# A change to a kernel

A Trainium2 kernel in Tile. Each change is traced through the code before it is run; then its result is given, and at the end why.

## The reference

~~~python
import numpy as np
import jax
import jax.numpy as jnp
def _softmax(x, axis=-1):
    return jax.nn.softmax(x, axis=axis)
def _gelu(x):
    return jax.nn.gelu(x, approximate=True)
def _silu(x):
    return jax.nn.silu(x)
def _sigmoid(x):
    return jax.nn.sigmoid(x)
def _layernorm(x, axis=-1, eps=1e-05):
    m = jnp.mean(x, axis=axis, keepdims=True)
    v = jnp.var(x, axis=axis, keepdims=True)
    return (x - m) / jnp.sqrt(v + eps)
def _scatter_add(tgt, idx, src, axis=0):
    return tgt.at[idx].add(src)
def _segment_sum(src, seg, n):
    return jax.ops.segment_sum(src, seg, n)
kernel_name = 'mk_xattn_seq_d1_seqx_r4_088bf2'
def setup_inputs(seed: int=0):
    np.random.seed(seed)
    _w = jnp.asarray
    def _rec_inputs():
        import jax
        import jax.numpy as jnp
        _rk = jax.random.key(seed)
        x = -0.000719 + 1.001 * jax.random.normal(jax.random.fold_in(_rk, 1), (8, 112, 320), jnp.float32)
        _lenS = 112 - jax.random.randint(jax.random.fold_in(_rk, 7), (8,), 0, max(1, 112 // 4) + 1, jnp.int32)
        _lenS2 = 375 - jax.random.randint(jax.random.fold_in(_rk, 8), (8,), 0, max(1, 375 // 4) + 1, jnp.int32)
        _ctx_2048P = jax.random.normal(jax.random.fold_in(_rk, 11), (8, 16, 512), jnp.float32)
        _ctx_2048c = jax.random.dirichlet(jax.random.fold_in(_rk, 511), 0.3 * jnp.ones((16,), jnp.float32), (8, 375))
        _ctx_2048t = jnp.einsum('bsk,bkd->bsd', _ctx_2048c, _ctx_2048P)
        _ctx_2048t = _ctx_2048t * jax.lax.rsqrt(jnp.mean(jnp.square(_ctx_2048t)) + 1e-12) * 0.953939
        ctx_2048 = 0.00257118 + 0.99863 * (_ctx_2048t + 0.3 * jax.random.normal(jax.random.fold_in(_rk, 611), (8, 375, 512), jnp.float32))
        fside_S_0 = jax.random.uniform(jax.random.fold_in(_rk, 12), (112,), jnp.float32, 0.0, 0.999706)
        return (x, ctx_2048, fside_S_0)
    x, ctx_2048, fside_S_0 = _rec_inputs()
    def _L0_xattn_setup():
        import jax, jax.numpy as jnp
        import numpy as np
        HEADS = 20
        NUM_TOKENS = 4
        IP_SCALE = 1.0
        SEM_SCALE = 0.5
        RESCALE = 1.0
        EPS = 1e-12
        def _l2norm(x, axis=-1):
            n = jnp.sqrt(jnp.sum(x * x, axis=axis, keepdims=True))
            return x / jnp.maximum(n, EPS)
        key = jax.random.key(seed)
        ks = jax.random.split(key, 10)
        B, S, C = (2, 256, 320)
        T, E = (81, 512)
        inp = {'hidden_states': jax.random.normal(ks[0], (B, S, C), jnp.float32), 'encoder_hidden_states': jax.random.normal(ks[1], (B, T, E), jnp.float32), 'spatial_mask': jax.random.uniform(ks[2], (S,), jnp.float32), 'W_q': jax.random.normal(ks[3], (C, C), jnp.float32) * C ** (-0.5), 'W_k': jax.random.normal(ks[4], (E, C), jnp.float32) * E ** (-0.5), 'W_v': jax.random.normal(ks[5], (E, C), jnp.float32) * E ** (-0.5), 'W_k_ip': jax.random.normal(ks[6], (E, C), jnp.float32) * E ** (-0.5), 'W_v_ip': jax.random.normal(ks[7], (E, C), jnp.float32) * E ** (-0.5), 'W_out': jax.random.normal(ks[8], (C, C), jnp.float32) * C ** (-0.5), 'b_out': jnp.zeros((C,), jnp.float32)}
        return inp
    _L0_xattn_all = _L0_xattn_setup()
    _L0_xattn_in = {k: v for k, v in _L0_xattn_all.items() if k in ('W_q', 'W_k', 'W_v', 'W_k_ip', 'W_v_ip', 'W_out', 'b_out')}
    del _L0_xattn_all
    return {'x': x, 'ctx_2048': ctx_2048, 'fside_S_0': fside_S_0, 'L0_xattn_W_q': _L0_xattn_in['W_q'], 'L0_xattn_W_k': _L0_xattn_in['W_k'], 'L0_xattn_W_v': _L0_xattn_in['W_v'], 'L0_xattn_W_k_ip': _L0_xattn_in['W_k_ip'], 'L0_xattn_W_v_ip': _L0_xattn_in['W_v_ip'], 'L0_xattn_W_out': _L0_xattn_in['W_out'], 'L0_xattn_b_out': _L0_xattn_in['b_out']}
def reference(x, ctx_2048, fside_S_0, L0_xattn_W_q, L0_xattn_W_k, L0_xattn_W_v, L0_xattn_W_k_ip, L0_xattn_W_v_ip, L0_xattn_W_out, L0_xattn_b_out):
    import jax
    import jax.numpy as jnp
    def _L0_xattn_ref(hidden_states, encoder_hidden_states, spatial_mask, W_q, W_k, W_v, W_k_ip, W_v_ip, W_out, b_out):
        import jax, jax.numpy as jnp
        import numpy as np
        HEADS = 20
        NUM_TOKENS = 4
        IP_SCALE = 1.0
        SEM_SCALE = 0.5
        RESCALE = 1.0
        EPS = 1e-12
        def _l2norm(x, axis=-1):
            n = jnp.sqrt(jnp.sum(x * x, axis=axis, keepdims=True))
            return x / jnp.maximum(n, EPS)
        B, S, C = hidden_states.shape
        H = HEADS
        Dh = C // H
        attn_scale = Dh ** (-0.5)
        residual = hidden_states
        text_ehs = encoder_hidden_states[:, :-NUM_TOKENS]
        ip_ehs = encoder_hidden_states[:, -NUM_TOKENS:]
        def heads(x):
            return x.reshape(B, -1, H, Dh).transpose(0, 2, 1, 3)
        q = heads(hidden_states @ W_q)
        k_t = heads(text_ehs @ W_k)
        v_t = heads(text_ehs @ W_v)
        scores_t = jnp.einsum('bhsd,bhtd->bhst', q, k_t) * attn_scale
        probs_t = jax.nn.softmax(scores_t, axis=-1)
        text_out = jnp.einsum('bhst,bhtd->bhsd', probs_t, v_t)
        text_out = text_out.transpose(0, 2, 1, 3).reshape(B, S, C)
        k_ip = heads(ip_ehs @ W_k_ip)
        v_ip = heads(ip_ehs @ W_v_ip)
        attn_scores = jnp.einsum('bhsd,bhnd->bhsn', q, k_ip) * attn_scale
        qsem = jnp.einsum('bhst,bte->bhse', probs_t, text_ehs)
        qsem = _l2norm(qsem)
        ip_n = _l2norm(ip_ehs)
        sem = jnp.einsum('bhse,bne->bhsn', qsem, ip_n)
        sem = jax.lax.stop_gradient(sem)
        fused = attn_scores + SEM_SCALE * sem
        probs_ip = jax.nn.softmax(fused, axis=-1)
        probs_ip = probs_ip * spatial_mask[None, None, :, None]
        ip_out = jnp.einsum('bhsn,bhnd->bhsd', probs_ip, v_ip)
        ip_out = ip_out.transpose(0, 2, 1, 3).reshape(B, S, C)
        out = text_out + IP_SCALE * ip_out
        out = out @ W_out + b_out
        out = out + residual
        return out / RESCALE
    x = _L0_xattn_ref(x, ctx_2048, fside_S_0, L0_xattn_W_q, L0_xattn_W_k, L0_xattn_W_v, L0_xattn_W_k_ip, L0_xattn_W_v_ip, L0_xattn_W_out, L0_xattn_b_out)
    return x
_drawn_inputs = setup_inputs
def setup_inputs(seed=0):
    import zlib
    import numpy as np
    out = dict(_drawn_inputs(seed))
    spreads = {'L0_xattn_b_out': (0.0, 0.1)}
    factors = {}
    for name, (base, spread) in spreads.items():
        noise = np.random.default_rng([zlib.crc32(name.encode()), seed]).standard_normal(out[name].shape)
        drawn = base * np.exp(spread * noise) if base else spread * noise
        out[name] = jnp.asarray(drawn.astype(out[name].dtype))
    for name, factor in factors.items():
        out[name] = (out[name] * factor).astype(out[name].dtype)
    return out
~~~

## The kernel

This version passes the check below. Parts that the changes do not touch are left out, as marked.

~~~python
from contextlib import ExitStack
import concourse.bass as bass
import concourse.tile as tile
from concourse import mybir
from concourse.masks import make_identity
from concourse._compat import with_exitstack
F32 = mybir.dt.float32
AF = mybir.ActivationFunctionType
ALU = mybir.AluOpType
AX = mybir.AxisListType
HEADS = 20
NIP = 4
# ... lines 13 to 29 left out
):
    nc = tc.nc
    P = 128
    B, S, C = x.shape
    T, E = ehs.shape[1:]
    H = HEADS
    D = C // H
    TT = T - NIP
    NT = (T + P - 1) // P
    TP = NT * P
    NE = E // P
    HC = P // D
    NC = (C + P - 1) // P
    CP = NC * P
    FULL = C // P
    REST = C - FULL * P
    RG = 32
    HN = H * NIP
    KH = (TT + 1) // 2
    VW = NIP + 1 + D
    UW = TT + VW
    UV = UW - D
    SCALE = D ** -0.5
    N = B * NIP
    LEAD = 2
    GROUP = 4
    NG = H // GROUP
    BLK = TP // RG
    QN = P // RG
# ... lines 59 to 61 left out
    UCOL = QN * GW
    assert (H, D, NC, NT, P) == (20, 16, 3, 3, 128) and RG == 2 * D
    DEAL = ((0, 1, 2, 3), (3, 1, 2, 0), (2, 3, 0, 1))
    def dealt(b, c):
        return DEAL[c] if b > 0 else DEAL[0]
    groups = [[i * HC + 2 * a + r for a in range(GROUP)] for i in range(2) for r in range(2)]
    groups.append([2 * HC + 2 * (a % 2) + a // 2 for a in range(GROUP)])
    const = ctx.enter_context(tc.tile_pool(name="const", bufs=1))
    io = ctx.enter_context(tc.tile_pool(name="io", bufs=2))
    work = ctx.enter_context(tc.tile_pool(name="work", bufs=2))
    small = ctx.enter_context(tc.tile_pool(name="small", bufs=3))
    dram = ctx.enter_context(tc.tile_pool(name="dram", bufs=2, space=bass.MemoryType.DRAM))
    ps_qd = ctx.enter_context(tc.tile_pool(name="ps_qd", bufs=4, space=bass.MemoryType.PSUM))
    ps_sc = ctx.enter_context(tc.tile_pool(name="ps_sc", bufs=2, space=bass.MemoryType.PSUM))
    ps_mm = ctx.enter_context(tc.tile_pool(name="ps_mm", bufs=2, space=bass.MemoryType.PSUM))
    turn = []
    pools = {"mm": ps_mm, "sc": ps_sc, "qd": ps_qd}
    def bank(name, spare=False):
        tag = turn.pop(0) if turn else "sc" if spare else "mm"
        return pools[tag].tile([P, 512], F32, tag=tag, name=name)
    engines = {mybir.EngineType.PE, mybir.EngineType.SP, mybir.EngineType.DVE}
# ... lines 83 to 89 stand in the diff
    wk_sb = const.tile([P, NE, C], F32, tag="wk_sb", name="wk_sb")
    wv_sb = const.tile([P, NE, C], F32, tag="wv_sb", name="wv_sb")
    wip = work.tile([P, UCOL], F32, tag="u", name="wip")
    wkip_sb = wip[:, : NE * C].rearrange("p (e f) -> p e f", f=C)
    wvip_sb = wip[:, NE * C : 2 * NE * C].rearrange("p (e f) -> p e f", f=C)
# ... lines 95 to 100 stand in the diff
    bias_sb = const.tile([S, C], F32, tag="bias_sb", name="bias_sb")
    def load_channels(eng, t, w):
        eng.dma_start(t[:, :FULL, :C], w[: FULL * P, :].rearrange("(i p) f -> p i f", p=P))
        eng.dma_start(t[:REST, FULL, :C], w[FULL * P :, :])
    def load_embed(eng, t, w):
        eng.dma_start(t[:, :, :C], w.rearrange("(p e) f -> p e f", e=NE))
    def chunk(t, e):
        return t.rearrange("t (p e) -> t e p", e=NE)[:, e, :]
    def load_ctx(b):
        ct = io.tile([P, NT, E], F32, tag="ct", name=f"ct_{b}")
        if b > 0:
            v = ct.rearrange("p c e -> p (c e)").rearrange("p (j f) -> p j f", f=P)
            full = TT // RG
            nc.gpsimd.memset(v[:, full, :], 0.0)
            for a in range(QN):
# ... lines 116 to 119 left out
            for a in range(QN):
                nc.sync.dma_start(
                    v[a * RG : a * RG + TT - full * RG, full, :],
                    ehs[b, full * RG : TT, a * P : (a + 1) * P],
# ... lines 124 to 133 left out
    nc.scalar.dma_start(ip_sb, ehs[:, TT:, :])
    wv_in = work.tile([P, BLK, P], F32, tag="xgT", name="wv_in")
    wv_in = wv_in.rearrange("p j k -> p (j k)")[:, : NE * C].rearrange("p (e f) -> p e f", f=C)
    load_embed(nc.sync, wv_in, w_v)
    pairs = [[0]] + [list(range(b, min(b + 2, B))) for b in range(1, B, 2)]
    def blocks_of(bs):
        t0, n = bs[0] * S, -(-len(bs) * S // RG)
        return min(t0, B * S - n * RG), n
    def load_turned(eng, bs):
        t0, n = blocks_of(bs)
        rows = x.rearrange("b s c -> (b s) c")[t0 : t0 + n * RG, :]
        for q in range(QN):
# ... lines 146 to 149 left out
    ident = const.tile([P, P], F32, tag="ident", name="ident")
    make_identity(nc, ident)
    nc.gpsimd.memset(x_in[:, :, XW:], 0.0)
    nc.gpsimd.memset(wq_sb[:, FULL, :], 0.0)
    load_turned(nc.sync, pairs[0])
    load_embed(nc.sync, wk_sb, w_k)
    loaded[1] = load_ctx(1)
    def load_query_weights(eng, quadrants):
        for q in quadrants:
            w = w_q[q * XW : (q + 1) * XW, :]
            own = slice(q * RG, (q + 1) * RG)
            eng.dma_start(
                wq_sb[own, :FULL, :C], w[: FULL * RG, :].rearrange("(i c) f -> c i f", c=RG)
            )
            last = XW - FULL * RG
            eng.dma_start(wq_sb[q * RG : q * RG + last, FULL, :C], w[FULL * RG :, :])
    half = const.tile([P, NT, P], F32, tag="half", name="half")
    def halves(c):
        nc.gpsimd.memset(half[:, c, :], 1.0)
        for p, q in enumerate(DEAL[c]):
            nc.gpsimd.memset(half[p * RG : (p + 1) * RG, c, q * RG : (q + 1) * RG], 0.5)
    halves(0)
    hmask = const.tile([P, HC], F32, tag="hmask", name="hmask")
    nc.vector.tensor_reduce(
        hmask, ident.rearrange("p (h d) -> p h d", d=D), AX.X, ALU.add
    )
    nc.vector.tensor_scalar_mul(hmask, hmask, SCALE)
    emask = const.tile([P, 2], F32, tag="emask", name="emask")
# ... lines 178 to 192 left out
        attn_ring.append(const.tile([S, CP], F32, tag=f"attn_{i}", name=f"attn_{i}"))
    def more_constants():
        halves(1)
        halves(2)
        nc.gpsimd.memset(wo_sb[REST:, FULL, :], 0.0)
        for at in attn_ring:
            nc.gpsimd.memset(at[:, C:], 0.0)
    ipT = const.tile([P, NE, N], F32, tag="ipT", name="ipT")
    ipnT = const.tile([P, NE, N], F32, tag="ipnT", name="ipnT")
    kip = const.tile([P, NC, N], F32, tag="kip", name="kip")
    kipb = const.tile([P, NC, HC, NIP], F32, tag="kipb", name="kipb")
    vipd = dram.tile([N, C], F32, tag="vipd", name="vipd", bufs=1)
    vipx = dram.tile([H, NIP, C], F32, tag="vipx", name="vipx", bufs=1)
    def order_values():
        wv_by = wv_sb[:, :, :C].rearrange("p e (a g d) -> p e a g d", g=NG, d=D)
        for i in range(FULL):
# ... lines 209 to 212 left out
        last = wv_in[:, :, FULL * P :].rearrange("p e (u v d) -> p e u v d", v=2, d=D)
        for v in range(2):
            nc.vector.tensor_copy(wv_by[:, :, 2 * v : 2 * v + 2, 2 * FULL, :], last[:, :, :, v, :])
    parts = [slice(n * C // 2, (n + 1) * C // 2) for n in range(2)]
    def normalised_prompts():
        sq = early[:, 1]
        ss = small.tile([N, 1], F32, tag="ipss", name="ipss", bufs=1)
        nc.vector.tensor_tensor_reduce(
            out=sq, in0=ip_sb, in1=ip_sb, scale=1.0, scalar=0.0, op0=ALU.mult, op1=ALU.add,
# ... lines 222 to 224 left out
        rn = small.tile([N, 1], F32, tag="iprn", name="iprn", bufs=1)
# ... lines 226 to 229 left out
        yield
        for src, dst, n in ((ipn, ipnT, "n"), (ip_sb, ipT, "r")):
            ps = bank(f"ps_ipT{n}", spare=n == "r")
            for e in range(NE):
# ... lines 234 to 236 left out
            nc.vector.tensor_copy(
                dst, ps[:, : NE * N].rearrange("p (e n) -> p e n", n=N)
            )
            yield
    def prompt_projections():
        ps = bank("ps_kv")
        for e in range(NE):
            for i, w in enumerate((wkip_sb, wvip_sb)):
                for n, part in enumerate(parts):
                    m = 2 * i + n
                    nc.tensor.matmul(
# ... lines 248 to 251 left out
                        stop=(e == NE - 1),
                    )
        kv = work.tile([P, CP], F32, tag="vip", name="kv", bufs=1)
        nc.scalar.copy(kv[:N, parts[0]], ps[:N, : C // 2])
        nc.scalar.copy(kv[:N, parts[1]], ps[N : 2 * N, : C // 2])
        nc.scalar.copy(kv[2 * N :, : C // 2], ps[2 * N :, : C // 2])
        nc.gpsimd.tensor_copy(kv[:N, C:], kv[:N, FULL * P : C])
        yield
        ps = bank("ps_kipT")
# ... lines 261 to 264 left out
        nc.scalar.copy(kip, ps[:, : NC * N].rearrange("p (i n) -> p i n", n=N))
        for i in range(NC):
            nc.gpsimd.tensor_tensor(
                kipb[:, i],
                kip[:, i, :NIP].unsqueeze(1).to_broadcast([P, HC, NIP]),
                hmask.unsqueeze(2).to_broadcast([P, HC, NIP]),
                ALU.mult,
            )
        yield
        for n, part in enumerate(parts):
# ... lines 275 to 282 stand in the diff
        t0, n = blocks_of(bs)
        if bs[0] not in inputs_turned:
            inputs_turned[bs[0]] = work.tile(
                [P, NC, 2 * S], F32, tag="xT", name=f"xT_{bs[0]}", bufs=1
            )
        xT = inputs_turned[bs[0]]
        nc.vector.transpose(
            xT[:, i0:i1, : n * RG].rearrange("p i (j r) -> p j i r", r=RG),
            x_in[:, :n, i0 * RG : i1 * RG].rearrange("p j (i c) -> p j i c", c=RG),
        )
    def project_queries(bs):
        n = len(bs)
        at = bs[0] * S - blocks_of(bs)[0]
        xT = inputs_turned.pop(bs[0])[:, :, at : at + n * S]
        qm = work.tile([P, NC, 2, 2 * S], F32, tag="qm", name=f"qm_{bs[0]}", bufs=2)
        qT = const.tile([P, NC, S], F32, tag="qT", name="qT") if bs[0] == 0 else None
        for j, b in enumerate(bs):
            queries[b] = (qT, qm, j)
        for i in range(NC):
            ps = bank(f"ps_q_{bs[0]}_{i}")
            if i == FULL and bs[0] > 0 and n > 1:
                w = n * S // 2
                for j in range(NC):
                    for h in range(2):
                        nc.tensor.matmul(
                            ps[h * REST : (h + 1) * REST, :w],
                            wq_sb[:, j, FULL * P : C],
# ... lines 310 to 313 left out
                for h in range(2):
                    own = slice(h * REST, (h + 1) * REST)
# ... lines 316 to 321 left out
                yield
# ... lines 323 to 335 left out
            if qT is not None:
                nc.scalar.copy(qT[:, i, :], ps[:, :S])
            yield
    st = {}
    def load_next(b):
        if 2 <= b < B:
            loaded[b] = load_ctx(b)
    def begin(b):
        s = st[b] = dict(ct=loaded.pop(b))
        s["ctxT"] = work.tile([P, NE, TP], F32, tag="ctxT", name=f"ctxT_{b}")
        if b == 0:
            nc.gpsimd.memset(s["ctxT"][:, :, T:], 0.0)
        s["kT"] = work.tile([P, NC, T], F32, tag="kT", name=f"kT_{b}")
        s["vd"] = dram.tile([TP, C], F32, tag="vd", name=f"vd_{b}")
        s["u"] = work.tile([P, UCOL], F32, tag="u", name=f"u_{b}")
        s["vr"] = work.tile([P, BLK, NG, D], F32, tag="vr", name=f"vr_{b}")
        s["ipl"] = work.tile([S, H, NIP], F32, tag="ipl", name=f"ipl_{b}")
        s["ss"] = work.tile([S, H], F32, tag="ss", name=f"ss_{b}")
        s["pvs"] = work.tile([S, H, VW], F32, tag="pvs", name=f"pvs_{b}")
        if b < B - 1:
            s["vip"] = work.tile([S, NIP, H, D], F32, tag="vipb", name=f"vip_{b}")
    def region(b, c):
        u = st[b]["u"].rearrange("p (q w) -> p q w", w=GW)
# ... lines 359 to 363 left out
    def transposed_context(b):
        begin(b)
        s = st[b]
        ct, ctxT = s["ct"], s["ctxT"]
# ... lines 368 to 378 left out
        for c in range(NT):
            rows = min(P, TT - c * P)
            ps = bank(f"ps_c_{b}_{c}")
            for e in range(NE):
# ... lines 383 to 387 left out
            o = ctxT[:, :, c * P : c * P + rows]
# ... lines 389 to 391 left out
            else:
                nc.scalar.copy(o, i)
            yield
    def awake(n, end=False):
        ps = bank(f"ps_w_{n}", spare=not end)
        for _ in range(n):
            nc.tensor.matmul(ps[:, :P], ident, ident, start=True, stop=True)
    def first_gram():
        ctxT = st[0]["ctxT"]
        banks = []
        for c in range(NT):
            banks.append(ps_qd.tile([P, 512], F32, tag="qd", name=f"ps_g_0_{c}"))
            if c == NT - 1:
                nc.gpsimd.tensor_copy(ctxT[:, :, TT:T], ipnT[:, :, :NIP])
                load_query_weights(nc.gpsimd, range(1, QN))
            c0, c1 = c * P, min(c * P + P, T)
            for r in range(c + 1):
                for e in range(NE):
                    nc.tensor.matmul(
                        banks[r][:, c0 - r * P : c1 - r * P],
                        ctxT[:, e, r * P : (r + 1) * P],
                        ctxT[:, e, c0:c1],
                        start=(e == 0),
                        stop=(e == NE - 1),
# ... lines 416 to 418 left out
                yield
    def doubled(ps, c, h, deal=()):
        t0 = c * P
        k = min(P, TT - t0)
        g = ug[:, GCOL[c] : GCOL[c] + T - t0]
        common = (QN - 1) * RG if deal else 0
        nc.scalar.mul(g[:, common:], ps[:, common : T - t0], 2.0)
        for p, q in enumerate(deal):
            if q < QN - 1:
                own = slice(p * RG, (p + 1) * RG)
# ... lines 429 to 432 left out
    def gram(b):
        ctxT = st[b]["ctxT"]
        for c in range(NT):
            t0 = c * P
            ps = bank(f"ps_g_{b}_{c}")
            for e in range(NE):
                for p, q in enumerate(DEAL[c]):
                    s0 = q * RG if e > 0 or left_out(b, c) else 0
                    nc.tensor.matmul(
                        ps[p * RG : (p + 1) * RG, s0 : T - t0],
                        ctxT[:, e, t0 + q * RG : t0 + (q + 1) * RG],
                        ctxT[:, e, t0 + s0 : T],
                        start=(e == 0),
                        stop=(e == NE - 1),
                    )
            doubled(ps, c, c, DEAL[c] if left_out(b, c) else ())
            yield
    def gram_to_groups(b, blocks, eng=nc.sync):
        for q in blocks:
            for a in range(GROUP):
                eng.dma_start(
                    st[b]["u"][a * RG : (a + 1) * RG, q * GW : (q + 1) * GW],
                    ug[q * RG : (q + 1) * RG, :],
                )
    def prompt_keys(b):
        nc.gpsimd.tensor_copy(st[b]["kT"][:, :, TT:], kip[:, :, b * NIP : (b + 1) * NIP])
    def keys(b):
# ... lines 460 to 466 stand in the diff
                    ps[:, :TT],
                    wk_sb[:, e, i * P : (i + 1) * P],
                    s["ctxT"][:, e, :TT],
                    start=(e == 0),
                    stop=(e == NE - 1),
                )
            nc.scalar.copy(s["kT"][:, i, :TT], ps[:, :TT])
            yield
        last_keys(b, bank(f"ps_k_{b}_{FULL}", spare=0 < b < B - 1))
        yield
    def last_keys(b, ps):
        s = st[b]
        for e in range(NE):
            for n in range(2):
                nc.tensor.matmul(
                    ps[n * REST : (n + 1) * REST, : min((n + 1) * KH, TT) - n * KH],
                    wk_sb[:, e, FULL * P :],
                    s["ctxT"][:, e, n * KH : min((n + 1) * KH, TT)],
                    start=(e == 0),
                    stop=(e == NE - 1),
                )
        for n in range(2):
            t = slice(n * KH, min((n + 1) * KH, TT))
            for m in range(2):
                nc.scalar.copy(
                    s["kT"][m * REST : (m + 1) * REST, FULL, t],
                    ps[n * REST : (n + 1) * REST, : t.stop - t.start],
                )
    def values(b):
        s = st[b]
        s["vext"] = work.tile([P, NT, C], F32, tag="vext", name=f"vext_{b}", bufs=1)
        ctxT, vext = s["ctxT"], s["vext"]
        if b > 1 and b % 2 == 0:
            two_chunks(b)
# ... lines 501 to 514 stand in the diff
            two_chunks(b)
# ... lines 516 to 536 stand in the diff
        nc.gpsimd.tensor_tensor(s4, a12, s2, ALU.subtract)
# ... lines 538 to 552 stand in the diff
            ps = bank(f"ps_vs_{b}")
# ... lines 554 to 561 stand in the diff
        times(s1, t1, p5)
        times(s3, t3, p7)
        plus(p7, p7, p6)
        plus(c22, p7, p5)
        plus(p5, p5, p6)
        times(a12, b21, c11)
        plus(c11, c11, p1)
        times(s4, b22, c12)
        plus(c12, c12, p5)
        times(a22, t4, c21)
        plus(c21, c21, p7)
    def values_to_dram(b, eng, c0=0, c1=NT):
        s = st[b]
        if b == 0:
            eng.dma_start(
                s["vd"][c0 * P : c1 * P].rearrange("(c p) x -> p c x", p=P),
                s["vext"][:, c0:c1, :C],
# ... lines 579 to 592 stand in the diff
        s = st[b]
        w = NG * D
        for a in range(GROUP):
            nc.sync.dma_start(
                s["vr"][a * RG : (a + 1) * RG, c0 * QN : c1 * QN].rearrange(
                    "p j g d -> p j (g d)"
                ),
                s["vd"][c0 * P : c1 * P, a * w : (a + 1) * w].rearrange("(j i) x -> i j x", i=RG),
            )
    def prompt_values(b):
        nc.sync.dma_start(
            st[b]["vip"].rearrange("p n h d -> p (n h d)"),
# ... lines 605 to 611 left out
    def load_prompt_values_by_head():
        t = io.tile([P, NT, E], F32, tag="ct", name="bd")
        st[B - 1]["xb"] = t[:S, 2, :C]
# ... lines 615 to 630 left out
    def placed(b, g, chunks=range(NT)):
        s = st[b]
        for c in chunks:
            nc.gpsimd.tensor_copy(
                region(b, c)[:, :, UV - c * P :], s["vr"][:, c * QN : (c + 1) * QN, g, :]
            )
    def prompt_logits(b):
        s = st[b]
        qT = queries[b][0]
        ps = bank(f"ps_ip_{b}")
# ... lines 641 to 649 left out
        nc.scalar.copy(s["ipl"], ps[:S, :HN].rearrange("p (h n) -> p h n", n=NIP))
        yield
    def scores(b, g, a, early=False, ps=None):
        s = st[b]
        _, qm, j = queries[b]
        i, r = g // 2, g % 2
        if early and (g + a // 2) % 2:
            ps = ps_qd.tile([P, 512], F32, tag="qd", name=f"ps_s_{b}_{g}_{a}")
        elif ps is None:
            ps = ps_sc.tile([P, 512], F32, tag="sc", name=f"ps_s_{b}_{g}_{a}")
        w = T if b > 0 else TT
        if i == FULL:
            r = a // 2
        nc.tensor.matmul(
            ps[:S, :w],
            qm[a * RG : (a + 1) * RG, i, r, j * S : (j + 1) * S],
            s["kT"][a * RG : (a + 1) * RG, i, :w],
# ... lines 667 to 670 left out
    def probabilities(b, g, a):
        s = st[b]
        ps = s.pop(("sc", g, a))
# ... lines 674 to 682 left out
        rows = xg[a * RG : a * RG + S // QN, :, :TT]
        eng = nc.scalar if (b, g, a) == (B - 1, NG - 1, GROUP - 1) else nc.sync
        eng.dma_start(rows, p)
    def transposed(b, g, j0=0, j1=BLK):
# ... lines 687 to 689 left out
        if ("xT", g) not in st[b]:
            st[b]["xT", g] = work.tile([P, BLK, P], F32, tag="xgT", name=f"xgT_{b}_{g}")
        xT = st[b]["xT", g]
        n = BLK // (2 if b == B - 1 or (b, g) == (0, 0) or j1 - j0 < BLK else 1)
        for j in range(j0, j1, n):
            nc.vector.transpose(
                xT[:, j : j + n].rearrange("p j (k q) -> p q j k", q=QN),
                xg[:, :, j * RG : (j + n) * RG].rearrange("p q (j k) -> p q j k", k=RG),
            )
    def product(b, g, j, heads):
        s = st[b]
        xT = s["xT", g]
        banks = s["qd", g]
        c, q = j // QN, j % QN
        p = dealt(b, c).index(q)
# ... lines 705 to 712 left out
    def products_in(b, g, tags):
        st[b]["qd", g] = [
            pools[tag].tile([P, 512], F32, tag=tag, name=f"ps_qd_{b}_{g}_{a}")
            for a, tag in enumerate(tags)
        ]
    def multiplied(b, g):
        turned_round = b == B - 1 and g % 2 and g < NG - 1
        products_in(b, g, ("mm", "mm", "sc", "sc") if turned_round else ("qd",) * GROUP)
        for j in range(BLK):
            product(b, g, j, range(GROUP))
            yield
        del st[b]["xT", g]
    def value_sums(b, g, a0=0, a1=GROUP):
        s = st[b]
        for h, ps in list(zip(groups[g], s["qd", g]))[a0:a1]:
            nc.scalar.copy(s["pvs"][:, h, :], ps[:S, TT:UW])
    def shared(b, g, n):
        s = st[b]
        some = list(enumerate(zip(groups[g], s["qd", g])))[:n]
        t = work.tile([P, NE, TP], F32, tag="ctxT", name=f"shared_{b}_{g}")
        prods = [t[:S, a, :TT] for a, _ in some]
        p = s["p", g]
        for a, (h, ps) in some:
            nc.scalar.copy(s["pvs"][:, h, :], ps[:S, TT:UW])
            nc.scalar.copy(prods[a], ps[:S, :TT])
        yield
        for a, _ in some:
            nc.gpsimd.tensor_tensor(prods[a], prods[a], p[:, a, :], ALU.mult)
        yield
        for a, (h, _) in some:
            nc.scalar.activation(prods[a], prods[a], AF.Copy, accum_out=s["ss"][:, h : h + 1])
            yield
    def reduced(b, g, a0=0, a1=GROUP):
        s = st[b]
        for a, (h, ps) in list(enumerate(zip(groups[g], s["qd", g])))[a0:a1]:
            p = s["p", g][:, a, :]
            nc.vector.tensor_tensor_reduce(
                out=p,
                in0=ps[:S, :TT],
                in1=p,
                scale=1.0,
                scalar=0.0,
                op0=ALU.mult,
                op1=ALU.add,
                accum_out=s["ss"][:, h : h + 1],
            )
# ... lines 759 to 765 stand in the diff
        def sm(name):
            return small.tile([S, H], F32, tag=name, name=f"{name}_{b}", bufs=1)
        def sm4(name):
            return small.tile([S, H, NIP], F32, tag=name, name=f"{name}_{b}", bufs=1)
        def over_ip(t):
            return t.unsqueeze(2).to_broadcast([S, H, NIP])
        pvs = s["pvs"]
        z = pvs[:, :, NIP]
# ... lines 774 to 784 left out
        yield
        nc.scalar.activation(rn, rn, AF.Sqrt)
        if b % 2 or b == B - 2:
# ... lines 788 to 790 left out
        if "xb" not in s:
            s["xb"] = work.tile([S, C], F32, tag="xb", name=f"xb_{b}", bufs=1)
            with_bias(b)
        yield
# ... lines 795 to 797 left out
        nc.vector.scalar_tensor_tensor(fu, fu, SEM_SCALE, s["ipl"], ALU.mult, ALU.add)
# ... lines 799 to 801 left out
        yield
        ex = sm4("ex")
        nc.scalar.activation(ex, fu, AF.Exp)
        yield
        sx = sm("sx")
        nc.vector.tensor_reduce(sx, ex, AX.X, ALU.add)
# ... lines 808 to 811 left out
        yield
        wv = s["vip"]
        by = w.rearrange("p h n -> p n h").unsqueeze(3).to_broadcast([S, NIP, H, D])
        for some in (slice(0, 2), slice(2, 4)) if b == B - 2 else (slice(0, NIP),):
            eng.tensor_tensor(wv[:, some], wv[:, some], by[:, some], ALU.mult)
            if some.stop < NIP:
                yield
        eng.tensor_tensor(wv[:, :2], wv[:, :2], wv[:, 2:], ALU.add)
        for i in range(2):
            if b == B - 2:
                yield
            eng.tensor_tensor(ah, ah, wv[:, i], ALU.add)
        yield
        ps = bank(f"ps_a_{b}", spare=True)
# ... lines 826 to 829 left out
        aT = work.tile([P, NC, S], F32, tag="aT", name=f"aT_{b}")
        nc.scalar.copy(aT, ps[:, : NC * S].rearrange("p (i s) -> p i s", s=S))
        yield
        ps = bank(f"ps_o_{b}", spare=b == B - 2)
# ... lines 834 to 837 left out
        yield
        ob = work.tile([S, C], F32, tag="ob", name=f"ob_{b}", bufs=1)
        nc.vector.tensor_tensor(ob, ps[:S, :C], s["xb"], ALU.add)
        yield
# ... lines 842 to 844 left out
    def ending(b, bd):
# ... lines 846 to 868 left out
        ps = bank("ps_bT", spare=True)
# ... lines 870 to 903 left out
        ps_o.append(ps_qd.tile([P, 512], F32, tag="qd", name=f"ps_o_{b}_1"))
# ... lines 905 to 914 left out
        nc.tensor.matmul(
            ps_o[1][:S, : C // 2], ident[:S, :S], s["xb"][:, parts[1]], start=True, stop=False
        )
        projected(range(FULL))
# ... lines 919 to 922 left out
        divided(slice(h0, H))
# ... lines 924 to 926 left out
        nc.vector.scalar_tensor_tensor(fu, fu, SEM_SCALE, s["ipl"], ALU.mult, ALU.add)
# ... lines 928 to 931 left out
        turned_attention(range(FULL, NC))
        nc.scalar.copy(bw, ps_bw[:HN, :C])
        nc.vector.tensor_reduce(sx, ex, AX.X, ALU.add)
        nc.vector.reciprocal(rx, sx)
        nc.vector.scalar_tensor_tensor(w, ex, sm_sb, over_ip(rx), ALU.mult, ALU.mult)
        yield
        ps = bank(f"ps_wT_{b}")
        nc.tensor.transpose(ps[:HN, :S], w.rearrange("s h n -> s (h n)"), ident[:S, :S])
        wT = work.tile([P, NE, TP], F32, tag="ctxT", name=f"wT_{b}")[:, 0, :S]
        nc.scalar.copy(wT[:HN], ps[:HN, :S])
        projected(range(FULL, NC))
        for ps, part in zip(ps_o, parts):
            nc.tensor.matmul(ps[:S, : C // 2], wT[:HN], bw[:, part], start=False, stop=True)
        yield
        ob = work.tile([S, C], F32, tag="xb", name=f"ob_{b}", bufs=1)
        low, high = parts
        nc.vector.tensor_tensor(ob[:, low], ps_o[0][:S, : C // 2], s["xb"][:, low], ALU.add)
        nc.sync.dma_start(out[b, :, low], ob[:, low])
        nc.scalar.copy(ob[:, high], ps_o[1][:S, : C // 2])
        nc.scalar.dma_start(out[b, :, high], ob[:, high])
        del st[b]
        yield
    def drain(*gens):
        for gen in gens:
            for _ in gen:
                pass
    steps = [(b, g) for b in range(B) for g in range(NG)]
    gens = {}
    def run(key, make, pieces=1):
        if key not in gens:
            gens[key] = make()
        for _ in range(pieces):
# ... lines 964 to 978 left out
    next(prompts)
    order_values()
    turned_inputs(pairs[0])
    drain(products)
    gram_to_groups(0, (0, 1))
    gram_to_groups(0, (2, 3), nc.gpsimd)
    drain(transposed_context(1))
    run(("v", 0), lambda: values(0))
# ... lines 987 to 993 stand in the diff
    values_to_groups(0)
    for a in range(GROUP):
        scores(0, 0, a, early=True)
        probabilities(0, 0, a)
    run(("q", 0), None)
    run(("k", 0), None)
    for a in range(GROUP):
        scores(0, 1, a, early=True)
# ... lines 1002 to 1009 left out
    turn[:] = ["mm", "mm", "sc"]
# ... lines 1011 to 1020 left out
    def k(b, pieces=1):
        run(("k", b), lambda: keys(b), pieces)
# ... lines 1023 to 1026 left out
    def q(b, pieces=1):
        for bs in pairs:
            if bs[0] == b:
                run(("q", b), lambda: project_queries(bs), pieces)
    def turned(b, pieces=1):
        if LEAD <= b < B:
            run(("c", b), lambda: transposed_context(b), pieces)
    LOW, HIGH = (0, 1), (2, 3)
    def coming_scores(n, heads, tag):
        for a in heads:
            ps = pools[tag].tile([P, 512], F32, tag=tag, name=f"ps_s_{n}_{a}")
            scores(*steps[n], a, ps=ps)
    def coming_probabilities(n, heads):
        for a in heads:
            probabilities(*steps[n], a)
    def alone(n):
        for j, _ in enumerate(multiplied(*steps[n])):
            for at, heads, tag in ((0, HIGH, "sc"), (1, LOW, "mm")):
                if j == at:
# ... lines 1046 to 1052 stand in the diff
        b, g = one
        tags = ("mm", "sc") if b % 2 and g == NG - 1 else ("sc", "mm")
        ends = (BLK - 2, BLK - 1)
        products_in(b, g, ("qd",) * GROUP)
        for j in range(BLK - 2):
            product(b, g, j, range(GROUP))
            if j < 2:
                heads = (HIGH, LOW)[j]
                coming_scores(n + LEAD, heads, tags[j])
                coming_probabilities(n + LEAD, heads)
            if j == 1:
                if n in late:
                    transposed(*two, 0, BLK // 2)
                transposed(*two, BLK // 2, BLK)
            if j % QN == QN - 1:
                placed(*two, (j // QN,))
        if n == 3:
            load_channels(nc.gpsimd, wo_sb, w_out)
# ... lines 1071 to 1077 stand in the diff
            for j in ends:
                product(b, g, j, here)
# ... lines 1080 to 1086 stand in the diff
        if g in (1, 2):
            f(b - 1, 2)
        reduced(b, g)
        if g == 2:
            turned(b + 2)
        value_sums(b, g)
        if b % 2 == 0 and b > 0 and g == 1:
            turned_inputs(pairs[b // 2 + 1], 0, FULL)
        b, g = two
        for j in range(1, BLK - 2):
            product(b, g, j, range(GROUP))
            if j == 4:
                coming_scores(n + 1 + LEAD, HIGH, "qd")
                coming_probabilities(n + 1 + LEAD, HIGH)
            if j == 7:
                coming_scores(n + 1 + LEAD, LOW, "qd")
                coming_probabilities(n + 1 + LEAD, LOW)
        for heads in (HIGH, LOW):
            for j in ends:
# ... lines 1106 to 1112 stand in the diff
        if b % 2 == 0:
            if g in (1, 2):
                gram_to_groups(nb, (g - 1,))
            if g == 3:
                todo = [lambda: gram_to_groups(nb, (3,)), lambda: values_to_groups(nb)]
                for move in reversed(todo) if nb == B - 1 else todo:
                    move()
        else:
            if g in (0, 1):
                gram_to_groups(nb, (g,))
    def behind(n):
        b, g = steps[n]
        nb = b + 1
        two = steps[n + 1 : min(n + 3, len(steps) - NG + 1)]
        def tr(i):
            if i < len(two):
                transposed(*two[i], 0, BLK // (1 + i))
        if b % 2 == 0 and g == 0:
            if n == 0:
                turn[:] = ["sc", "sc", "mm"]
                turned_inputs(pairs[1])
            else:
                turn[:] = ["qd"] * 4 + ["mm"]
# ... lines 1136 to 1138 left out
                if b - 1 < B - 2:
                    prompt_values(b - 1)
            if n:
                token_sums(nb)
                gr(nb)
                tr(0)
            if n:
                gr(nb, 2)
                f(b - 1)
            v(nb)
            if n == 0:
# ... lines 1150 to 1160 stand in the diff
                prompt_keys(nb)
                tr(0)
                v(nb)
                q(nb)
                values_to_dram(nb, nc.scalar, 0, 2)
                v(nb)
# ... lines 1167 to 1181 stand in the diff
            if b > 0:
# ... lines 1183 to 1189 stand in the diff
            gr(nb + 1, 3)
            if b > 0:
                f(b - 1)
            if n + 1 not in late:
                tr(1)
            load_next(b + 3)
# ... lines 1196 to 1205 stand in the diff
            prompt_values(b)
            f(b, 2)
        elif g == 1:
            turn[:] = ["qd"] * 7 + ["sc", "mm", "mm"]
            gram_to_groups(nb, (2,))
            nc.scalar.preload_act_table(AF.Sqrt)
            q(b)
            k(b)
            f(b - 1)
            nc.scalar.preload_act_table(AF.Exp)
            k(nb)
            tr(0)
            f(b - 1)
            v(nb)
            tr(1)
            f(b - 1)
# ... lines 1222 to 1227 stand in the diff
            load_turned(nc.gpsimd, pairs[(b + 3) // 2])
            v(nb)
            f(b - 1)
            values_to_dram(nb, nc.sync, 2)
            tr(0)
            k(nb)
            f(b - 1, 2)
            tr(1)
            gram_to_groups(nb, (3,))
            values_to_groups(nb, 2)
        assert not turn, (b, g, turn)
    for n in range(0, len(steps) - NG, 2):
# ... lines 1240 to 1246 left out
        if b % 2 == 0 and b > 0 and g == 2:
            turned_inputs(pairs[b // 2 + 1], FULL, NC)
# ... lines 1249 to 1256 left out
        if (b, g) == (B - 2, 2):
            bd = load_prompt_values_by_head()
    b = B - 1
    before = ("f", b - 1)
    sums = iter(())
    def coming(g, heads):
        for a in heads:
            if g == 1:
                ps = ps_qd.tile([P, 512], F32, tag="qd", name=f"ps_s_{b}_{g + LEAD}_{a}")
            else:
                ps = bank(f"ps_s_{b}_{g + LEAD}_{a}", spare=a > 1)
# ... lines 1268 to 1274 left out
    for g in range(NG):
        if g == 1:
            run(("f", b - 2), None)
        for j, _ in enumerate(multiplied(b, g)):
# ... lines 1279 to 1285 left out
            if g == 1 and j == 4:
                last_keys(b, ps_qd.tile([P, 512], F32, tag="qd", name=f"ps_k_{b}_{FULL}"))
                run(before, None)
                placed(b, g + 1, (0,))
                next(sums)
# ... lines 1291 to 1296 left out
            if g == 3 and j == 0:
                next(sums)
            if g == 3 and j == 3:
                placed(b, g + 1, (0,))
                transposed(b, g + 1)
                drain(sums)
# ... lines 1303 to 1305 left out
        held, sums = sums, shared(b, g, n)
# ... lines 1307 to 1320 left out
    drain(sums)
# ... lines 1322 to 1366 left out
    for i, (shape, dtype) in enumerate(_OUTS):
# ... lines 1368 to 1374 left out
~~~

## The check

Each version is built for the chip and then run in the instruction-level simulator with its race detector on. The run must end, and the outputs must be finite and agree with the reference within bounds. A version can fail by a data race, a semaphore race, a deadlock, NaN or inf, wrong values, a read of memory that it has not written, or a refusal by the build. The simulator fills memory that was never written with NaN and refuses most reads of bytes that still belong to an earlier tile. Tile gives a tile its slot at its first write; tiles of one tag take their slots in the order in which the code first writes them, while other ready work may be reordered; a deadlock over slots is found when the kernel is built.

## Change 1, to the kernel above

~~~diff
--- before.py
+++ after.py
@@ -83,7 +83,6 @@
     ctx.enter_context(tc.manual_schedule(engines=engines))
     prologue = ctx.enter_context(ExitStack())
     prologue.enter_context(tc.manual_schedule())
-    x_sb = const.tile([S, B, C], F32, tag="x_sb", name="x_sb")
     XW = C // QN
     x_in = const.tile([P, 2 * S // RG, NC * RG], F32, tag="x_in", name="x_in")
     wq_sb = const.tile([P, NC, CP], F32, tag="wq_sb", name="wq_sb")
@@ -95,6 +94,7 @@
     wo_sb = const.tile([P, NC, C], F32, tag="wo_sb", name="wo_sb")
     CH = C // 2
     wvt = const.tile([P, 4, 2, CH], F32, tag="wvt", name="wvt")
+    wkt = const.tile([P, 4, 2, P], F32, tag="wkt", name="wkt")
     early = wvt.rearrange("p i k f -> p (i k f)")[:N, : 2 * E].rearrange("p (i f) -> p i f", f=E)
     ip_sb = early[:, 0]
     sm_sb = const.tile([S, 1], F32, tag="sm_sb", name="sm_sb")
@@ -275,8 +275,10 @@
             m = 2 + n
             nc.sync.dma_start(vipd[:, part], kv[m * N : (m + 1) * N, : C // 2])
         yield
-    def load_inputs(b0, b1):
-        nc.gpsimd.dma_start(x_sb[:, b0:b1, :], x[b0:b1].rearrange("b s c -> s b c"))
+    own_inputs = {}
+    def load_inputs(b):
+        own_inputs[b] = work.tile([S, C], F32, tag="xo", name=f"xo_{b}", bufs=3)
+        nc.gpsimd.dma_start(own_inputs[b], x[b])
     queries = {}
     inputs_turned = {}
     def turned_inputs(bs, i0=0, i1=NC):
@@ -460,7 +462,10 @@
         s = st[b]
         if b > 1:
             prompt_keys(b)
-        for i in range(FULL):
+        if seven(b):
+            two_halves(b)
+            yield
+        for i in range(0 if not seven(b) else FULL, FULL):
             ps = bank(f"ps_k_{b}_{i}")
             for e in range(NE):
                 nc.tensor.matmul(
@@ -501,14 +506,17 @@
             yield
         for c in range(0 if b < 2 else 2, NT):
             ps = bank(f"ps_v_{b}_{c}")
+            m = P if b < 2 else HALF - P
             for e in range(NE):
-                nc.tensor.matmul(
-                    ps[:, :C],
-                    ctxT[:, e, c * P : (c + 1) * P],
-                    wv_sb[:, e, :],
-                    start=(e == 0),
-                    stop=(e == NE - 1),
-                )
+                for h in range(P // m):
+                    t0 = c * P if b < 2 else h * HALF
+                    nc.tensor.matmul(
+                        ps[h * m : (h + 1) * m, :C],
+                        ctxT[:, e, t0 : t0 + m],
+                        wv_sb[:, e, :],
+                        start=(e == 0),
+                        stop=(e == NE - 1),
+                    )
             nc.scalar.copy(vext[:, c, :], ps[:, :C])
             yield
         if b > 1 and b % 2:
@@ -516,21 +524,27 @@
             yield
     LO, HI = slice(0, 2), slice(2, 4)
     EARLY, LATE = slice(0, CH), slice(CH, C)
-    def weight_sums():
-        b11, b12 = wv_sb[:, LO, EARLY], wv_sb[:, LO, LATE]
-        b21, b22 = wv_sb[:, HI, EARLY], wv_sb[:, HI, LATE]
-        t1, t2, t3, t4 = (wvt[:, i] for i in range(4))
+    HALF = TP // 2
+    TWICE = (slice(HALF - P, HALF), slice(TP - P, TP))
+    DEALT = ((2, 3, 4, 5), (8, 9, 10, 11), (0, 1, 6, 7))
+    def seven(b):
+        return b > 2 and b % 2 == 1
+    def weight_sums(w, sums, cut):
+        b11, b12 = w[:, LO, :cut], w[:, LO, cut : 2 * cut]
+        b21, b22 = w[:, HI, :cut], w[:, HI, cut : 2 * cut]
+        t1, t2, t3, t4 = (sums[:, i] for i in range(4))
         nc.gpsimd.tensor_tensor(t1, b12, b11, ALU.subtract)
         nc.gpsimd.tensor_tensor(t3, b22, b12, ALU.subtract)
         nc.gpsimd.tensor_tensor(t2, b22, t1, ALU.subtract)
         nc.gpsimd.tensor_tensor(t4, b21, t2, ALU.subtract)
     def token_sums(b):
         x = st[b]["ctxT"]
-        a11, a12 = x[:, LO, :P], x[:, HI, :P]
-        a21, a22 = x[:, LO, P : 2 * P], x[:, HI, P : 2 * P]
-        sums = work.tile([P, 4, 2, P], F32, tag="xs", name=f"xs_{b}", bufs=1)
+        t0 = 0 if seven(b) else HALF - P
+        a11, a12 = x[:, LO, t0:HALF], x[:, HI, t0:HALF]
+        a21, a22 = x[:, LO, HALF + t0 :], x[:, HI, HALF + t0 :]
+        sums = work.tile([P, 4, 2, HALF], F32, tag="xs", name=f"xs_{b}", bufs=1)
         st[b]["xs"] = sums
-        s1, s2, s3, s4 = (sums[:, i] for i in range(4))
+        s1, s2, s3, s4 = (sums[:, i, :, t0:] for i in range(4))
         nc.gpsimd.tensor_tensor(s1, a21, a22, ALU.add)
         nc.gpsimd.tensor_tensor(s2, s1, a11, ALU.subtract)
         nc.gpsimd.tensor_tensor(s3, a11, a21, ALU.subtract)
@@ -538,15 +552,13 @@
     def two_chunks(b):
         s = st[b]
         x, vext = s["ctxT"], s["vext"]
-        s1, s2, s3, s4 = (s["xs"][:, i] for i in range(4))
+        one, two = TWICE
+        s1, s2, s3, s4 = (s["xs"][:, i, :, one] for i in range(4))
         t1, t2, t3, t4 = (wvt[:, i] for i in range(4))
-        a11, a12 = x[:, LO, :P], x[:, HI, :P]
-        a22 = x[:, HI, P : 2 * P]
+        a11, a12 = x[:, LO, one], x[:, HI, one]
+        a22 = x[:, HI, two]
         b11, b21 = wv_sb[:, LO, EARLY], wv_sb[:, HI, EARLY]
         b22 = wv_sb[:, HI, LATE]
-        p1, p5, p6, p7 = (
-            work.tile([P, CH], F32, tag=f"v{n}", name=f"v{n}_{b}", bufs=1) for n in (1, 5, 6, 7)
-        )
         c11, c12 = vext[:, 0, EARLY], vext[:, 0, LATE]
         c21, c22 = vext[:, 1, EARLY], vext[:, 1, LATE]
         def times(a, t, to):
@@ -554,8 +566,43 @@
             for k in range(2):
                 nc.tensor.matmul(ps[:, :CH], a[:, k], t[:, k], start=(k == 0), stop=(k == 1))
             nc.scalar.copy(to, ps[:, :CH])
+        seven_products(
+            b, times, CH, (a11, a12, a22), (b11, b21, b22),
+            (s1, s2, s3, s4), (t1, t2, t3, t4), (c11, c12, c21, c22),
+        )
+    def two_halves(b):
+        s = st[b]
+        x, kT = s["ctxT"], s["kT"]
+        rest = TT - HALF
+        s1, s2, s3, s4 = (s["xs"][:, i] for i in range(4))
+        t1, t2, t3, t4 = (wkt[:, i] for i in range(4))
+        a11, a12, a22 = x[:, LO, :HALF], x[:, HI, :HALF], x[:, HI, HALF:TT]
+        b11, b21, b22 = wk_sb[:, LO, :P], wk_sb[:, HI, :P], wk_sb[:, HI, P : 2 * P]
+        c11, c12 = kT[:, 0, :HALF], kT[:, 1, :HALF]
+        c21, c22 = kT[:, 0, HALF:TT], kT[:, 1, HALF:TT]
+        def times(a, t, to):
+            ps = bank(f"ps_ks_{b}")
+            w = min(to.shape[-1], a.shape[-1])
+            for k in range(2):
+                nc.tensor.matmul(ps[:, :w], t[:, k], a[:, k], start=(k == 0), stop=(k == 1))
+            nc.scalar.copy(to, ps[:, :w])
+        seven_products(
+            b, times, HALF, (a11, a12, a22), (b11, b21, b22),
+            (s1, s2, s3, s4), (t1, t2, t3, t4), (c11, c12, c21, c22),
+        )
+    def seven_products(b, times, w, own_a, own_b, s_sums, t_sums, results):
+        a11, a12, a22 = own_a
+        b11, b21, b22 = own_b
+        s1, s2, s3, s4 = s_sums
+        t1, t2, t3, t4 = t_sums
+        c11, c12, c21, c22 = results
+        p1, p5, p6, p7 = (
+            work.tile([P, HALF], F32, tag=f"v{n}", name=f"v{n}_{b}", bufs=1)[:, :w]
+            for n in (1, 5, 6, 7)
+        )
         def plus(to, one, other):
-            nc.gpsimd.tensor_tensor(to, one, other, ALU.add)
+            n = to.shape[-1]
+            nc.gpsimd.tensor_tensor(to, one[:, :n], other[:, :n], ALU.add)
         times(a11, b11, p1)
         times(s2, t2, p6)
         plus(p6, p6, p1)
@@ -579,14 +626,15 @@
             )
             return
         for c in range(c0, c1):
+            blocks = DEALT[c] if b > 1 else range(c * QN, (c + 1) * QN)
+            to = [(i // QN) * P + DEAL[i // QN].index(i % QN) * RG for i in blocks]
             q = 0
             while q < QN:
-                p, n = DEAL[c].index(q), 1
-                while q + n < QN and p + n < QN and DEAL[c][p + n] == q + n:
+                n = 1
+                while q + n < QN and to[q + n] == to[q] + n * RG:
                     n += 1
-                to = c * P + p * RG
                 eng.dma_start(
-                    s["vd"][to : to + n * RG], s["vext"][q * RG : (q + n) * RG, c, :C]
+                    s["vd"][to[q] : to[q] + n * RG], s["vext"][q * RG : (q + n) * RG, c, :C]
                 )
                 q += n
     def values_to_groups(b, c0=0, c1=NT):
@@ -759,7 +807,7 @@
         if a1 == GROUP:
             del s["p", g]
     def with_bias(b):
-        nc.gpsimd.tensor_tensor(st[b]["xb"], x_sb[:, b, :], bias_sb, ALU.add)
+        nc.gpsimd.tensor_tensor(st[b]["xb"], own_inputs.pop(b), bias_sb, ALU.add)
     def finish(b):
         s = st[b]
         eng = nc.gpsimd
@@ -987,7 +1035,7 @@
     run(("v", 0), None, 2)
     values_to_dram(0, nc.scalar)
     nc.gpsimd.tensor_copy(wq_sb[:, :, C:], wq_sb[:, :, FULL * P : C])
-    weight_sums()
+    weight_sums(wv_sb, wvt, CH)
     run(("q", 0), lambda: project_queries(pairs[0]))
     run(("k", 0), lambda: keys(0))
     run(("q", 0), None)
@@ -1046,7 +1094,7 @@
                     coming_scores(n + LEAD, heads, tag)
                     coming_probabilities(n + LEAD, heads)
         transposed(*steps[n + 1])
-    inputs = {5: (0, 2), 9: (2, 5), 19: (5, B)}
+    inputs = {5 + 5 * b - b % 2: b for b in range(B - 2)} | {31: B - 2, 33: B - 1}
     late = (1, 5)
     def pair(n):
         one, two = steps[n], steps[n + 1]
@@ -1071,7 +1119,7 @@
             nc.gpsimd.dma_start(sm_sb, smask.unsqueeze(1))
             nc.gpsimd.dma_start(bias_sb, b_out.partition_broadcast(S))
         if n in inputs:
-            load_inputs(*inputs[n])
+            load_inputs(inputs[n])
         products_in(*two, (tags[1],) * 2 + (tags[0],) * 2)
         for there, here in ((HIGH, LOW), (LOW, HIGH)):
             product(*two, 0, there)
@@ -1080,7 +1128,7 @@
         del st[b]["xT", g]
         placed(*two, (NT - 1,))
         moved(b, g)
-        if g > 1 and g != 2:
+        if g > 2 and (b % 2 or b == 0):
             turned(b + 2)
         if b % 2 and g in (0, NG - 1):
             f(b - 1 - (g == 0))
@@ -1106,7 +1154,7 @@
                 product(b, g, j, heads)
         del st[b]["xT", g]
         moved(b, g)
-        if one in ((b, 2), (b, 3)):
+        if one == (b, 2) or one == (b, 3) and (b % 2 or b == 0):
             turned(b + 2, 1 + (one == (0, 3)))
     def moved(b, g):
         nb = b + 1
@@ -1150,11 +1198,12 @@
                 k(nb)
                 run(("pp",), prompt_projections)
             if n:
+                values_to_dram(nb, nc.scalar, 2)
                 tr(1)
                 f(b - 1, 2)
             load_next(b + 2)
         elif b % 2 == 0 and g == 2:
-            turn[:] = ["qd"] * (8 if b else 3) + ["mm"]
+            turn[:] = ["qd"] * 12 + ["sc", "mm", "mm"] if b else ["qd"] * 3 + ["mm"]
             gram_to_groups(nb, (2,))
             if b == 0:
                 run(("pp",), None)
@@ -1167,15 +1216,16 @@
                 values_to_dram(nb, nc.scalar, 2)
                 run(("pp",), None)
             else:
-                values_to_dram(nb, nc.gpsimd, 2)
+                q(nb)
                 k(nb)
                 tr(0)
+                turned(b + 2)
                 v(nb)
-                q(nb)
+                turned(b + 2)
                 values_to_dram(nb, nc.gpsimd, 0, 2)
             tr(1)
         elif b % 2 == 0 and nb < B - 1:
-            turn[:] = ["qd"] * (4 + (b > 0)) + ["mm", "mm"]
+            turn[:] = ["qd"] * 4 + ["mm", "mm"]
             turned(b + 2)
             token_sums(b + 2)
             q(nb)
@@ -1183,7 +1233,8 @@
                 f(b - 1)
             else:
                 run(("t", b), lambda: prompt_logits(b))
-            k(nb)
+            if b == 0:
+                k(nb)
             tr(0)
             if b > 0:
                 f(b - 1)
@@ -1196,10 +1247,9 @@
             f(b)
             prompt_values(b)
         elif b % 2 == 0:
-            turn[:] = ["qd"] * 4 + ["mm"]
+            turn[:] = ["qd"] * 3 + ["mm"]
             q(nb, 2)
             f(b - 1)
-            k(nb)
             nc.scalar.preload_act_table(AF.Sqrt)
             tr(0)
             f(b - 1, 2)
@@ -1222,6 +1272,8 @@
             values_to_dram(nb, nc.sync, 0, 2)
             if b == B - 3:
                 prompt_values_by_head()
+            if b == 1:
+                weight_sums(wk_sb, wkt, P)
         else:
             turn[:] = ["qd"] * 3 + ["sc"]
             values_to_groups(nb, 0, 2)
~~~

### Trace

1. Hunks in order.
   - `x_sb` (const, 8·320·4 = 10240 B) goes; `wkt` (4·2·128·4 = 4096 B) comes.
   - `load_inputs(b)` fills a tile of tag `xo`, three slots.
   - `keys` calls `two_halves` when `seven(b)`, that is b = 3, 5, 7.
   - `values`: for b > 1 the plain chunk 2 becomes two 64-token pieces.
   - `weight_sums` gains arguments; `token_sums` gets a window or full halves; `xs` grows to [P,4,2,192].
   - `two_chunks` works on `TWICE`; `two_halves` and `seven_products` are new; tags v1, v5, v6, v7 widen to 192.
   - `values_to_dram` maps blocks by `DEALT`.
   - `with_bias` pops `own_inputs`; the `inputs` table is new.
   - `turned`, `k`, `q`, `values_to_dram` calls and `turn` lists move in `pair` and `behind`.
   - `weight_sums(wk_sb, wkt, P)` runs at b == 1.

2. Constants: TT = 371, T = 375, TP = 384, HALF = 192, CH = 160, QN = 4, RG = 32. `TWICE` is tokens 64:192 and 256:384. For b > 1, `vext` chunk 0 is blocks 2,3,4,5, chunk 1 is blocks 8..11, and chunk 2 has `t0 = h * HALF`, m = 64: tokens 0:64 and 192:256, blocks 0,1,6,7. `DEALT` says the same. The outputs `ps[h * m : (h + 1) * m, :C]` start at partitions 0 and 64, in different quadrants of one bank. Both open with start at e = 0; the Trainium skill's page on PSUM says that groups in different quadrants of one bank are independent. This closes.

3. Is the seven-product algebra still right for values? With s2 = s1 − a11, s4 = a12 − s2, t2 = b22 − t1, the sum for c12 is a11·b11 + (s1 − s2)·t1 + a12·b22 = a11·b12 + a12·b22. Rows are the token pairs (64+i, 256+i); `token_sums` for even b takes t0 = 64, giving 64:192 and 256:384, stored at `sums[..., 64:]`. `s["xs"][:, i, :, one]` reads 64:192, exactly those bytes. For odd b the sums are full and the same slice picks the same tokens. This closes.

4. Keys, b = 3: `times` gives `t` as stationary [128 × 128] and `a` as moving, w = 192, or 179 for `a22` and c21. c11 = `kT[:, 0, :192]`, c12 = `kT[:, 1, :192]`, c21 and c22 are 179 wide. `plus` cuts both inputs to `to.shape[-1]`, so c22 takes 179 columns of p7 and p5. All operands of gpsimd are in SBUF. 192 fp32 fit one bank. `wkt` is filled at step (1,1) and first read at (2,2). `last_keys` covers the remaining 64 channels. This closes.

5. Do the `turn` lists still empty?
   - Step (2,2): `["qd"] * 12 + ["sc", "mm", "mm"]` is 15. `q(3)` takes 1, `k(3)` 7, `v(3)` 7: 15. The old list of 9 was k 1, v 7, q 1, so the count agrees if `turned(b + 2)` takes none for b > 0.
   - Step (2,4): one k less, 7 becomes 6; for b = 0 the old sum 6 stays with k kept.
   - Step (6,4): k goes, 4 becomes 3.
   - Step (3,1): 10 = q 1, k(3) last piece 1, k(4) 1, v(4) 7.
   - This closes on the printed lines.

6. `xs` has one slot. `token_sums(3)` at (2,0) is read by `k(3)` and `v(3)` at (2,2), both before `token_sums(4)` at (2,4). For 4, `v(4)` at (3,1) comes before `token_sums(5)` at (4,0). No reader follows the next first write.

7. `inputs` gives 0 at 5, 1 at 9, 2 at 15, 3 at 19, 4 at 25, 5 at 29, 6 at 31, 7 at 33. The old table also loaded 0 at 5 and 1 at 9, so odd n does reach `pair`. `with_bias(0)` is in the second piece of `finish(0)`; behind (0,4) runs one piece, and the next comes at b = 1, g = 1. Three slots hold 5, 6, 7 together. The loop's own lines 1240 to 1246 are left out.

8. Space: −10240, + 3·1280 = 3840, + 4096, + 2048 for `xs`, + 4·32·4 = 512: a net of +256 B. The total cannot be formed from the printed parts.

9. The DRAM path for odd b, b = 3. At (2,0), after `v(nb)` made chunk 2, `values_to_dram(nb, nc.scalar, 2)` stores blocks 0,1,6,7. At (2,2), `two_chunks` and then `values_to_dram(nb, nc.gpsimd, 0, 2)` store the other eight. `values_to_groups(nb)` follows in `moved` at g == 3. All 384 rows are written before the read. This closes.

10. The same path for even b ≥ 2, b = 2 first. `values` does `two_chunks` as its first piece and chunk 2 as its second. At (1,1), `v(nb)` runs one piece (7 of the 10 banks in step 5), then `values_to_dram(nb, nc.sync, 0, 2)`. Destinations:
    - chunk 0, blocks 2,3,4,5: `DEAL[0]` puts 2, 3 at rows 64 and 96; `DEAL[1] = (3, 1, 2, 0)` puts 4 at 128+96 = 224 and 5 at 160.
    - chunk 1, blocks 8..11: all in rows 256:384.
    
    Rows 0:64, 128:160 and 192:224 of `vd_2` are blocks 0, 1, 7, 6 and wait for `vext` chunk 2.

11. Who reads next? At (1,3) the branch opens with `values_to_groups(nb, 0, 2)`, which loads `s["vd"][0:256, ...]`. Only afterwards come `v(nb)`, making chunk 2, and `values_to_dram(nb, nc.sync, 2)`. Could another call store chunk 2 earlier? `moved` for odd b only calls `gram_to_groups`; `behind` at odd b has just these two `v(nb)`, and its banks (v 1, k 1, two in `f` make the four of `["qd"] * 3 + ["sc"]`) leave no room for another. Before the change chunks 0 and 1 held rows 0:256 exactly, so the early read was sound; with `DEALT` it is not.

12. What does the read find? Tile orders accesses as the code writes them, so the later store waits behind this load instead of feeding it. The `dram` pool has `bufs=2`; `vd_2` has its first write in step 10. The 128 missing rows have never been written as `vd_2` and still hold an earlier tile's data. The closing `values_to_groups(nb, 2)` reloads only rows 256:384, so `vr` blocks from 0:256 would stay wrong as well. The same holds for b = 4 and 6.

13. Weighing: steps 2 to 7 and 9 close, and step 8 leaves only a small unknown. Steps 10 to 12 are certain on every schedule, first met at step (1,3) for b = 2: a load of `vd_2` rows 0:64, 128:160 and 192:224 before any store to them. The forecast is a refused read of bytes that the tile has not written. Were DRAM slots unchecked, stale values of batch 0 would give wrong outputs instead.

Verdict before the run: it reads memory that it has not written, or goes out of bounds (chance of passing: 4 in 100).

### Result

The version produced NaN or inf.

~~~text
NonfiniteError: vd_2_974 has 10240 nan elements, 50%
~~~

## Trying a fix

Steps 10 and 11 found this. The message counts 10240 NaN elements, which is 128 missing rows times the 80 columns of one load; 50% is 128 of the 256 rows of `vd_2`. With `DEALT` kept, the repair must load those rows only after `values_to_dram(nb, nc.sync, 2)`.

~~~diff
--- before.py
+++ after.py
@@ -1277,5 +1277,4 @@
         else:
             turn[:] = ["qd"] * 3 + ["sc"]
-            values_to_groups(nb, 0, 2)
             load_turned(nc.gpsimd, pairs[(b + 3) // 2])
             v(nb)
@@ -1287,5 +1286,5 @@
             tr(1)
             gram_to_groups(nb, (3,))
-            values_to_groups(nb, 2)
+            values_to_groups(nb)
         assert not turn, (b, g, turn)
     for n in range(0, len(steps) - NG, 2):
~~~

One `values_to_groups(nb)` after both stores reads all 384 written rows, for batches 2, 4 and 6. It still precedes the `placed` calls of `pair` that read `vr`. No tile, bank or byte is added, and `nc.sync` already carried a load behind that store. The main risk is a second fault hidden by the NaN, in the new key products or in a left-out line; it is moderate, since the build had already succeeded. Chance of passing: 86 in 100.

The patched version passed the check.

The 256 rows named in the try are those that one load reads; `vd_2` itself has 384. The pass confirms that one load written behind both stores finds all 384 rows, for batches 2, 4 and 6; the patched version was not run on a chip. This cures the fault and keeps `DEALT`. It gives up the early load. Rows 256:384 were already stored there, so `values_to_groups(nb, 2)` could stand first and `values_to_groups(nb, 0, 2)` last. That the load precedes every `placed` rests partly on left-out loop lines.

## Why change 1 failed

The deciding rule is that Tile orders accesses to a tile as the code writes them: a load written before a store does not receive it. It comes from Tile's tracking of each tile's accesses.

In the passing kernel the same early load was protected because chunks 0 and 1 of `vext` were exactly rows 0:256.

A chip would be harmed: half of that load would be whatever DRAM held, and nothing reloads it (not run).

The trace in hindsight. The cause was right, the kind of failure was not: the run gave NaN, not a refusal. Steps 10 and 11 decided it.

Step 12 is false in "still hold an earlier tile's data": the simulator held NaN there. Step 13 is false in "a refused read of bytes": the message is a `NonfiniteError`. Its "stale values of batch 0 would give wrong outputs" did not occur in the simulator; for a chip it stays not run.

Step 7 is false in "The old table also loaded 0 at 5 and 1 at 9": the old table `{5: (0, 2), 9: (2, 5), 19: (5, B)}` loaded batches 0 and 1 at 5 and batches 2 to 4 at 9; its odd keys still support the conclusion that odd n reaches `pair`. In step 5, "4 becomes 3" counts only the `"qd"` entries; the whole list goes from 5 to 4. Step 11's bank split and parts of steps 5 and 7 rest on left-out lines.

The space doubt of step 8 is settled: the patched version adds no tile, and it built and ran. The trace named no second fault, and the run of the patched version showed none.

To carry over. When a change re-deals which part of a scratch tile each store fills, or moves such a store or a load, check for every batch parity that the range of each load is fully stored by calls written before it.
